# A change to a kernel

A Trainium2 kernel in raw Bass. Each change is traced through the code before it is run; then its result is given, and at the end why.

## The inputs

From the reference program:

~~~python
kernel_name = 'mk_adj_resnorm_d2_adj_r2_01cb90'
~~~

The reference program's inputs, by name, type and shape:

~~~text
x: float32 [128, 128, 128]
adj: float32 [128, 128]
L0_gnn_W1: float32 [256, 128]
L0_gnn_b1: float32 [256]
L0_gnn_g1: float32 [256]
L0_gnn_be1: float32 [256]
L0_gnn_W2: float32 [128, 256]
L0_gnn_b2: float32 [128]
L0_gnn_g2: float32 [128]
L0_gnn_be2: float32 [128]
L1_gnn_Wg0: float32 [128, 128]
L1_gnn_bg0: float32 [128]
L1_gnn_Wg1: float32 [128, 128]
L1_gnn_bg1: float32 [128]
L1_gnn_Wih: float32 [4, 512, 128]
L1_gnn_Whh: float32 [4, 512, 128]
L1_gnn_bih: float32 [4, 512]
L1_gnn_bhh: float32 [4, 512]
~~~

## The kernel

This version passes the check below. Parts that the changes do not touch are left out, as marked.

~~~python
from contextlib import ExitStack
from dataclasses import dataclass
import numpy as np
import concourse.bass as bass
from concourse import mybir
ALU = mybir.AluOpType
ACT = mybir.ActivationFunctionType
AX_X = mybir.AxisListType.X
F32 = mybir.dt.float32
F16 = mybir.dt.float16
P = 128
BANK = 512
CB = BANK // P
GB = 2 * CB
EPS = 1e-5
W_SCALE = 16.0
AGG_SCALE = 16.0
I, F, G, O = range(4)
T_TILE = 16
@dataclass(frozen=True)
class Unit:
# ... lines 22 to 28 left out
    def last(self):
        return self.s == self.p - 1
    @property
    def kept(self):
        return self.p == 4 and self.last
# ... lines 34 to 57 left out
N_EARLY, N_GROUPED = 2 * 16, 28
# ... lines 59 to 70 left out
def late_units():
    order = [Unit(*(int(k) for k in word.split("."))) for word in LATE.split()]
    done = {Unit(1, n, 0) for n in range(N_EARLY)}
    for u in order:
# ... lines 75 to 77 left out
        done.add(u)
# ... lines 79 to 82 left out
UNITS = [Unit(1, n, 0) for n in range(N_EARLY)] + late_units()
NUMBER = {u: n for n, u in enumerate(UNITS)}
GATE0 = [sum(len(u.gates) for u in UNITS[:n]) for n in range(len(UNITS) + 1)]
PART0 = [sum(not u.first for u in UNITS[:n]) for n in range(len(UNITS) + 1)]
HALVES0 = [sum(not u.kept for u in UNITS[:n]) for n in range(len(UNITS) + 1)]
EARLY_RING, LATE_RING = 3, 6
def needs_before(n):
    u = UNITS[n]
    return UNITS[n - 1] in sources(u) or (not u.first and UNITS[n - 1] == Unit(u.p, u.tile, u.s - 1))
def halves_through(n):
    return HALVES0[n + 1]
def gate_bank(q):
    return q % EARLY_RING if q < GATE0[N_GROUPED] else (q - GATE0[N_GROUPED]) % LATE_RING
def gate_before(q):
    first = GATE0[N_GROUPED]
# ... lines 98 to 101 left out
N_SCALARE = 4
# ... lines 103 to 109 left out
def ln_slots():
    moves, lands, turns, stats, moments = {}, {}, {}, {}, {}
    end = len(UNITS) - 1
# ... lines 113 to 118 left out
    for tile in range(P // T_TILE):
        written = max(NUMBER[v] for v in sources(Unit(4, tile, 0)))
        if tile not in MOVED:
            wanted.append((max(written + 2, NUMBER[Unit(4, tile, 0)]), tile))
            continue
# ... lines 124 to 133 left out
            places.append((at, (tile, r)))
            free[tile in MOVED] = at + 1
    for at, piece in sorted(places):
        if piece[1] == 3 or piece[0] not in MOVED:
            put(turns, at, piece)
        put(stats, at + 1, piece)
        if piece[1] >= 2:
            put(moments, at + 1, (piece[0], 0 if piece[1] == 2 else 3))
    return moves, lands, turns, stats, moments
MOVES, LANDS, TURNS, STATS, MOMENTS = ln_slots()
def in_order(table):
    return [piece for n in sorted(table) for piece in table[n]]
MOVE_ORDER, TURN_ORDER, STAT_ORDER, MOMENT_ORDER = (in_order(t) for t in (MOVES, TURNS, STATS, MOMENTS))
assert MOVE_ORDER == in_order(LANDS)
TAIL = MOMENTS[len(UNITS) - 1]
# ... lines 149 to 154 stand in the diff
    parts = {}
    for n in sorted(MOMENTS):
        for piece in MOMENTS[n]:
            if piece in POOLED:
                for k, r in enumerate(moment_rows(piece)):
                    later = (0, 1, 3)[k] if piece[0] + 1 in MOVED else 0
                    parts.setdefault(n + later, []).append((piece, r))
    return parts
def write_slots():
    slots = {}
    move_of = {tile: n for n in MOVES for tile in MOVES[n]}
    for n in sorted(MOMENTS):
        for tile, r in MOMENTS[n]:
            at = n + (3 if r == 3 else 4)
            if r == 0 and move_of.get(tile + 2, at) <= n + 7:
# ... lines 170 to 175 left out
def resnorm_gnn_kernel(nc, x, adj, W1, b1, g1, be1, W2, b2, g2, be2,
# ... lines 177 to 183 left out
    PERIODS = Wih.shape[0]
    NG = 4 * PERIODS
    TILES = P // T_TILE
# ... lines 187 to 190 left out
    with ExitStack() as ctx:
        def sb(name, shape, dt=F32):
            return ctx.enter_context(nc.sbuf_tensor(name, shape, dt))
        def sem(name):
            return ctx.enter_context(nc.semaphore(name))
        ident = sb("ident", [P, P])
# ... lines 197 to 239 left out
        x1_tile = [half.rearrange("p k (t n) -> p (k t) n", n=P) for half in
                   [ring[:, 2 * k:2 * k + 2, :] for k in range(3)] + [slots[:, 10 + 2 * k:12 + 2 * k, :] for k in range(3)]]
        X1_RING = len(x1_tile)
# ... lines 243 to 248 left out
        for n, (p, k) in enumerate((p, k) for p, count in CELLS.items() for k in range(count)):
# ... lines 250 to 256 left out
        RELUS = 4
# ... lines 258 to 263 left out
        w12_rows = blocks[:, 28:32, :]
# ... lines 265 to 280 left out
        end_mv = sb("end_mv", [P, TILES, 5, 4 * CB])
        ps = ctx.enter_context(nc.psum_tensor("ps", [P, 8, BANK], F32))
        OUT = (2, 3, 4, 5)
        U0, Z, H0, U1, GNN = (3, 4), (5, 6), (7, 3), (4, 5), (6, 7)
        TURN = 6
        N_BLOCKED_GROUP = GROUPS - 2
        ld_adj, ld_w12, ld_wg, ld_vec, ld_bg = (
            sem(f"ld_{n}") for n in ("adj", "w12", "wg", "vec", "bg"))
        ld_lstm = [sem(f"ld_lstm{job}") for job in range(W_JOBS)]
        consts_done, prep_pe, prep_dve, dinv_done = (
            sem(n) for n in ("consts_done", "prep_pe", "prep_dve", "dinv_done"))
        w_turned, w_hi_done, w_lo_done = sem("w_turned"), sem("w_hi_done"), sem("w_lo_done")
        x_loaded = [sem(f"x_loaded{k}") for k in range(4)]
        agg_summed, agg_hi_done, agg_lo_done = sem("agg_summed"), sem("agg_hi_done"), sem("agg_lo_done")
        chan_summed, chan_stored, chan_stats = sem("chan_summed"), sem("chan_stored"), sem("chan_stats")
        bn_moments, bn_rstd_done, bn_step, bn_ready = (
            sem("bn_moments"), sem("bn_rstd_done"), sem("bn_step"), sem("bn_ready"))
        ahead_done, eps_added = sem("ahead_done"), sem("eps_added")
        g2_done, counts_set = sem("g2_done"), sem("counts_set")
        relu_done, out_summed, out_stored, out_stats = (
            sem("relu_done"), sem("out_summed"), sem("out_stored"), sem("out_stats"))
        res_loaded = [sem(f"res_loaded{k}") for k in range(4)]
        x1_spilled = [sem(f"x1_spilled{k}") for k in range(4)]
        z_ready, z_turned, y_ready, y_stats, ln_var, ln_step, ln_rstd, ln_offset, x1_ready = (
            sem(n) for n in ("z_ready", "z_turned", "y_ready", "y_stats", "ln_var", "ln_step", "ln_rstd",
                             "ln_offset", "x1_ready"))
        x1_ready_too = sem("x1_ready_too")
        u0_summed, u0_copied = sem("u0_summed"), sem("u0_copied")
        h0_summed, h0_copied = sem("h0_summed"), sem("h0_copied")
        u1_summed, u1_copied = sem("u1_summed"), sem("u1_copied")
        gnn_summed, gnn_hi_done, gnn_lo_done = sem("gnn_summed"), sem("gnn_hi_done"), sem("gnn_lo_done")
        gate_summed, gate_done, cell_part, cell_done, tanh_done, hid_done, hi_done, lo_done = (
            sem(n) for n in ("gate_summed", "gate_done", "cell_part", "cell_done", "tanh_done", "hid_done",
                             "hi_done", "lo_done"))
        x1_loaded = [sem(f"x1_loaded{k}") for k in range(X1_RING)]
# ... lines 316 to 321 stand in the diff
        out_written = [sem(f"out_written{k}") for k in range(X1_RING)]
        def split_weights(job):
            if job < PERIODS:
                return wih[:, :, job * BANK:(job + 1) * BANK]
            return whh[:, :, (job - PERIODS) * BANK:(job - PERIODS + 1) * BANK]
        def wait(eng, semaphore, count):
            if not isinstance(count, int) or count > 0:
                eng.wait_ge(semaphore, count)
        def columns(buffer, u):
            if u.blocked:
                return buffer[:, 0:BANK].rearrange("k (q t b) -> k t q b", q=4, b=CB)
            if u.p == 1:
                return buffer[:, 0:BANK].rearrange("k (t b) -> k t b", b=CB)
            return buffer[:, 0:u.cols].rearrange("k (w b) -> k w b", b=B)
        def gate_columns(buffer, u):
# ... lines 337 to 345 left out
            return hist[:, part, u.times(), :]
        def unit_output(u, part):
            if u.blocked:
                t0 = 32 * (u.tile - N_GROUPED)
                return hist[:, part, t0:t0 + 32, B - 4 * CB:B].rearrange("k t (q b) -> k t q b", b=CB)
            if u.p == 1:
                return hist[:, part, :, u.tile * CB:(u.tile + 1) * CB]
            if u.last:
                return hist[:, part, u.times(), :]
            return columns(hid_bufs[u.p, u.tile % CELLS[u.p]][:, part, :], u)
        def unit_cell(n):
            u = UNITS[n]
            if u.p == 1:
                return acts[:, n % 2, G, :]
            return cell_bufs[u.p, u.tile % CELLS[u.p]][:, 0:u.cols]
# ... lines 361 to 367 stand in the diff
        def _(sp):
            sp.dma_start(adj_n[:], adj).then_inc(ld_adj, 16)
            def load_x(c, slot):
                wait(sp, agg_summed, c - 3)
                sp.dma_start(x_in[:, slot, :].rearrange("p (b d) -> p b d", b=CB),
                             x_rows[:, c * CB:(c + 1) * CB, :]).then_inc(x_loaded[slot], 16)
            for c in range(4):
                load_x(c, c)
            sp.dma_start(bg1_rows, bg1.rearrange("(a n) -> a n", a=1).broadcast_to([P, P])).then_inc(ld_bg, 16)
            sp.dma_start(wg0_sb[:], Wg0).then_inc(ld_wg, 16)
            sp.dma_start(wg1_sb[:], Wg1).then_inc(ld_wg, 16)
            def load_weights(job):
                rows = Wih[job] if job < PERIODS else Whh[job - PERIODS + 1]
                sp.dma_start(lstm_rows[:, 4 * job:4 * job + 4, :], rows.rearrange("(g p) d -> p g d", p=P))\
                    .then_inc(ld_lstm[job], 16)
            for c in range(4, CHUNKS):
                load_x(c, c % 4)
                if c in W_LOAD_AT:
                    load_weights(W_LOAD_AT.index(c))
            def load_residual(g):
                sp.dma_start(res[g % 4], x_rows[:, g * GB:(g + 1) * GB, :]).then_inc(res_loaded[g % 4], 16)
            def spill(g):
                sp.wait_ge(x1_ready, scaled_through(g))
                if g == 0:
                    sp.wait_ge(x1_ready_too, len(VECTOR_ROWS))
                sp.dma_start(x1_rows[:, g * GB:(g + 1) * GB, :], res[g % 4]).then_inc(x1_spilled[g % 4], 16)
            sp.wait_ge(chan_summed, H1 * CHUNKS)
            for g in range(4):
                load_residual(g)
            for g in range(GROUPS):
                spill(g)
                if 2 <= g < GROUPS - 2:
                    sp.wait_ge(x1_spilled[(g - 2) % 4], 16 * ((g - 2) // 4 + 1))
                    sp.wait_ge(u0_summed, 2 * (g - 1))
                    load_residual(g + 2)
            def load_x1(tile):
                sp.dma_start(x1_tile[tile % X1_RING], x1_dram[:, tile * T_TILE:(tile + 1) * T_TILE, :])\
                    .then_inc(x1_loaded[tile % X1_RING], 16)
            for k in range(4):
                sp.wait_ge(x1_spilled[k], 16 * (GROUPS // 4))
            sp.wait_ge(gnn_summed, 2 * GROUPS)
            sp.wait_ge(gate_done, GATE0[N_EARLY])
            for tile in range(X1_RING):
                load_x1(tile)
            def move_rows(tile):
                n = MOVE_ORDER.index(tile)
                for s, done in enumerate((hi_done, lo_done)):
                    sp.wait_ge(done, halves_through(max(NUMBER[v] for v in sources(Unit(4, tile, 0)))))
                    wait(sp, h_added, 16 * (2 * n - 1 + s) if n else 0)
                    for m in range(CB):
                        t = tile * T_TILE + 4 * m
                        sp.dma_start(h_rows[:, s, 3 * m:3 * m + 3, :],
                                     hist[:, s, t:t + 3, :].rearrange("p t b -> p (t b)"),
                                     transpose=True).then_inc(h_moved[s], 16)
            def write_rows(piece):
                if piece in BY_SCALARE:
# ... lines 424 to 429 stand in the diff
                sp.dma_start(
                    out[:, tile * T_TILE:(tile + 1) * T_TILE, :].rearrange(
                        "b (m r) d -> b m r d", r=4)[:, :, rows, :],
                    x1_tile[tile % X1_RING].rearrange("p (m r) d -> p m r d", r=4)[:, :, rows, :])\
                    .then_inc(out_written[tile % X1_RING], 16)
                if piece[1] == 3 and tile + X1_RING < TILES:
                    sp.wait_ge(out_written[tile % X1_RING], 32 * (tile // X1_RING + 1))
                    sp.wait_ge(h_added, 32 * (len(MOVED) - 1))
                    load_x1(tile + X1_RING)
            for n in range(N_EARLY, max(WRITES) + 1):
                for tile in MOVES.get(n, ()):
                    move_rows(tile)
                for piece in WRITES.get(n, ()):
                    write_rows(piece)
            for k in range(X1_RING):
                sp.wait_ge(out_written[k], 32 * len(range(k, TILES, X1_RING)))
        @block.gpsimd
        def _(pool):
            nc.gpsimd.memset(vec_rows, 0.0).then_inc(consts_done, 1)
            nc.gpsimd.memset(ident[:], 0.0).then_inc(consts_done, 1)
# ... lines 450 to 455 left out
            for m, fill in ((off_diagonal, 0.0), (ident, 1.0), (ident16, 1.0)):
# ... lines 457 to 467 left out
            for n, (g, b0, b1) in enumerate(LN_PIECES):
# ... lines 469 to 474 left out
                if n < N_SCALARE:
                    nc.gpsimd.tensor_tensor(mv[:, 2, b0:b1], mv[:, 1, b0:b1], mv[:, 4, b0:b1], ALU.mult)\
                        .then_inc(ln_offset, 1)
                    continue
                if n == N_SCALARE:
                    pool.wait_ge(x1_ready, scaled_through(1))
                for b in range(GB):
                    row = res[g % 4][:, b, :]
                    last = nc.gpsimd.tensor_scalar(row, row, mv[:, 1, b:b + 1], mv[:, 4, b:b + 1],
                                                   ALU.subtract, ALU.mult)
                last.then_inc(x1_ready, 1)
            def add_rows(tile, s):
                n = MOVE_ORDER.index(tile)
                rows = first_rows(x1_tile[tile % X1_RING])
                pool.wait_ge(x1_loaded[tile % X1_RING], 16 * (tile // X1_RING + 1))
                pool.wait_ge(h_moved[s], 16 * CB * (n + 1))
                wait(pool, h_added, 16 * (2 * n + s))
                nc.gpsimd.dma_start(rows, h_rows[:, s, :, :].rearrange("p (m r) d -> p m (r d)", r=3),
                                    accum_op=ALU.add).then_inc(h_added, 16)
            def raise_rows(piece):
                n = MOMENT_ORDER.index(piece)
                tile, rows = piece[0], moment_rows(piece)
                cols = slice(rows.start * CB, rows.stop * CB)
                mv = end_mv[:, tile, :, :]
# ... lines 499 to 505 stand in the diff
                        .then_inc(end_offset, 1)
            def scale_row(piece, r):
                n, tile = MOMENT_ORDER.index(piece), piece[0]
                mv = end_mv[:, tile, :, :]
                pool.wait_ge(end_step, 4 * (n + 1))
                pool.wait_ge(end_rstd, n + 1)
                for m in range(CB):
                    row = x1_tile[tile % X1_RING][:, 4 * m + r, :]
                    k = r * CB + m
                    last = nc.gpsimd.tensor_scalar(row, row, mv[:, 1, k:k + 1], mv[:, 4, k:k + 1],
                                                   ALU.subtract, ALU.mult)
                if r == moment_rows(piece).stop - 1:
                    last.then_inc(end_scaled, 1)
            for n in range(N_EARLY, len(UNITS)):
# ... lines 520 to 524 left out
                    if piece not in MOMENTS.get(n, ()):
                        scale_row(piece, r)
                for piece in MOMENTS.get(n, ()):
                    raise_rows(piece)
                    for part, r in PARTS.get(n, ()):
                        if part == piece:
                            scale_row(piece, r)
        @block.tensor
        def _(pe):
            def keep_busy(bank, times):
                for _ in range(times):
                    nc.tensor.matmul(ps[:, bank, 0:P], ones[:], ones[:], start=True, stop=True)
            pe.wait_ge(consts_done, N_CONSTS - 3)
            keep_busy(3, 3)
            pe.wait_ge(ld_adj, 16)
# ... lines 540 to 552 stand in the diff
                for b in range(CB):
                    last = nc.tensor.matmul(ps[:, c % 2, b * P:(b + 1) * P], x_in[:, c % 4, b * P:(b + 1) * P],
                                            ahatT[:], start=True, stop=True)
                last.then_inc(agg_summed, 1)
            def low(c, h):
                pe.wait_ge(agg_lo_done, c + 1)
                nc.tensor.matmul(ps[:, 2 + 2 * (c % 2) + h, :], w1T[:, 0, h * P:(h + 1) * P], aggT[:, c % 2, 1, :],
                                 start=False, stop=True).then_inc(chan_summed, 1)
            def channels(c):
                pe.wait_ge(agg_hi_done, c + 1)
                wait(pe, chan_stored, H1 * (c - 1))
                acc = [ps[:, 2 + 2 * (c % 2) + h, :] for h in range(H1)]
                hi = aggT[:, c % 2, 0, :]
                for h in range(H1):
                    cols = slice(h * P, (h + 1) * P)
                    nc.tensor.matmul(acc[h], w1T[:, 0, cols], hi, start=True, stop=False)
                    nc.tensor.matmul(acc[h], w1T[:, 1, cols], hi, start=False, stop=False)
                    if c == CHUNKS - 1:
                        low(c, h)
                if c < CHUNKS - 1:
                    for h in range(H1):
                        low(c, h)
            def turn_weights(job):
                pe.wait_ge(ld_lstm[job], 16)
                for j in range(4):
# ... lines 578 to 586 stand in the diff
                if c == 1:
                    pe.wait_ge(prep_dve, RS_STEP)
                if c + 1 < CHUNKS:
                    aggregate(c + 1)
                channels(c)
                if c == 0:
                    pe.wait_ge(ld_vec, 9 * 16)
                    nc.tensor.transpose(ps[:, 6, 0:P], vec_rows, ident[:]).then_inc(prep_pe, 1)
                if c == U1_BIAS_AT:
                    pe.wait_ge(prep_dve, MINUS_C_STEP)
                    pe.wait_ge(ld_wg, 32)
                    nc.tensor.matmul(ps[:, 6, 0:P], minus_c[:, 0, :], wg1_sb[:], start=True, stop=True)\
                        .then_inc(prep_pe, 1)
            pe.wait_ge(prep_dve, PREP_STEPS)
            pe.wait_ge(agg_lo_done, CHUNKS)
# ... lines 602 to 604 left out
            keep_busy(OUT[0], 7)
            def second_layer(c, h):
                if h == 0:
                    wait(pe, out_stored, c + 1 - len(OUT))
                pe.wait_ge(relu_done, RELU_ORDER.index((c, h)) + 1)
                last = nc.tensor.matmul(ps[:, OUT[c % 4], :], w2T[:, h, :], relu1[c % RELUS][:, h, :],
                                        start=(h == 0), stop=(h == H1 - 1))
                if h == H1 - 1:
                    last.then_inc(out_summed, 1)
# ... lines 614 to 619 left out
            keep_busy(H0[0], 8)
            def lstm_unit(n):
                u = UNITS[n]
# ... lines 623 to 629 left out
                def acc(j):
                    return gate_columns(ps[:, gate_bank(GATE0[n] + j), :], u)
                def high_inputs(j):
                    wait(pe, gate_done, gate_before(GATE0[n] + j) + 1)
# ... lines 634 to 640 left out
                def low_inputs(j):
                    last = nc.tensor.matmul(acc(j), weights(wih, j)[0], x_lo, start=False, stop=u.first)
                    if u.first:
                        last.then_inc(gate_summed, 1)
# ... lines 645 to 667 left out
                for j in range(2, len(u.gates)):
                    if n == len(UNITS) - 1 and j == 3:
# ... lines 670 to 676 left out
            def blocked_group(n, g):
                u = UNITS[n]
                def gate(j):
                    return gate_columns(ps[:, gate_bank(GATE0[n] + j), :], u)[:, g, :, :]
# ... lines 681 to 684 left out
                for j in range(len(u.gates)):
                    wait(pe, gate_done, gate_before(GATE0[n] + j) + 1)
# ... lines 687 to 689 left out
                for j in range(len(u.gates)):
                    last = nc.tensor.matmul(gate(j), weights(j, 0), lo, start=False, stop=True)
                    if g == 1:
                        last.then_inc(gate_summed, 1)
            def turn_z(g, busy=(0, 0)):
                for h in range(2):
# ... lines 696 to 701 left out
                    for b in range(CB):
                        last = nc.tensor.transpose(ps[:, Z[h], b * P:(b + 1) * P], z_slot(g)[:, h * CB + b, :],
                                                   ident[:])
                    last.then_inc(z_turned, 1)
                    keep_busy(H0[0], busy[h])
            def mix_u0(g):
                for h in range(2):
# ... lines 709 to 711 left out
                    for b in range(CB):
                        row = h * CB + b
                        if g == 0 and row in VECTOR_ROWS:
                            pe.wait_ge(x1_ready_too, VECTOR_ROWS.index(row) + 1)
                        elif g < 2:
                            pe.wait_ge(x1_ready, scaled_rows(g, row))
                        last = nc.tensor.matmul(ps[:, U0[h], b * P:(b + 1) * P], res[g % 4][:, h * CB + b, :],
                                                adjT[:], start=True, stop=True)
                    last.then_inc(u0_summed, 1)
# ... lines 721 to 727 left out
            def layer_u1(g):
                for h in range(2):
# ... lines 730 to 732 left out
                    for b in range(CB):
                        last = nc.tensor.matmul(ps[:, U1[h], b * P:(b + 1) * P], h0T[:, h * CB + b, :],
                                                wg1_sb[:], start=True, stop=True)
                    last.then_inc(u1_summed, 1)
            def mix_gnn(g):
                for h in range(2):
                    pe.wait_ge(u1_copied, 2 * g + h + 1)
                    if h == 0:
                        wait(pe, y_ready, 2 * min(g + 2, GROUPS - 1) + 2)
                    by_time = ps[:, GNN[h], :].rearrange("p (n b) -> p n b", b=CB)
                    for b in range(CB):
                        last = nc.tensor.matmul(by_time[:, :, b], u1[:, h * CB + b, :], adjT[:],
                                                start=True, stop=True)
                    last.then_inc(gnn_summed, 1)
            def sum_last_residual():
                tile, r = LAST
                pe.wait_ge(x1_loaded[tile % X1_RING], 16 * (tile // X1_RING + 1))
# ... lines 750 to 765 stand in the diff
                last = NUMBER[Unit(4, tile, 3)]
                if r == 3:
                    pe.wait_ge(hid_done, last + 1)
                else:
                    pe.wait_ge(lo_done, halves_through(max(NUMBER[v] for v in sources(Unit(4, tile, 0)))))
                wait(pe, end_added, n - 1)
                for m in range(CB):
                    t = tile * T_TILE + 4 * m + r
                    acc = ps[:, TURN + n % 2, m * P:(m + 1) * P]
                    if r == 3:
                        done = nc.tensor.transpose(acc, acts[:, last % 2, O, m * P:(m + 1) * P], ident[:])
                        continue
                    nc.tensor.matmul(acc, hist[:, 0, t, :], ident16[:], start=True, stop=False)
                    done = nc.tensor.matmul(acc, hist[:, 1, t, :], ident16[:], start=False, stop=True)
                done.then_inc(h_turned, 1)
# ... lines 781 to 806 left out
            for n in range(N_EARLY, len(UNITS)):
                lstm_unit(n)
                if n < len(UNITS) - 1:
# ... lines 810 to 814 left out
        def _(act):
            act.wait_ge(consts_done, N_CONSTS - 3)
            nc.scalar.activation(act_warm[:], ones[:, 0:1], ACT.Sigmoid)
            act.dma_start(w12_rows[:, 0:2, :], W1.rearrange("(j p) d -> p j d", p=P)).then_inc(ld_w12, 16)
            act.dma_start(w12_rows[:, 2:4, :].rearrange("p j d -> p (j d)"), W2).then_inc(ld_w12, 16)
# ... lines 820 to 829 left out
            def store_channels(c):
                for h in range(H1):
                    act.wait_ge(chan_summed, H1 * c + h + 1)
                    nc.scalar.activation(store[:, h, c * BANK:(c + 1) * BANK], ps[:, 2 + 2 * (c % 2) + h, :],
                                         ACT.Identity, bias=vec[:, VB1 + h:VB1 + h + 1],
                                         scale=1.0 / (AGG_SCALE * W_SCALE))\
                        .then_inc(chan_stored, 1)
            def weights_hi(job):
                act.wait_ge(w_turned, job + 1)
                nc.scalar.activation(split_weights(job)[:, 0, :], ps[:, W_BANK[job], :], ACT.Copy,
                                     scale=W_SCALE).then_inc(w_hi_done, 1)
# ... lines 841 to 849 left out
            def relu_half(c, h):
# ... lines 851 to 854 left out
                nc.scalar.activation(relu1[c % RELUS][:, h, :], store[:, h, c * BANK:(c + 1) * BANK], ACT.Relu,
                                     bias=bn_shift[:, h:h + 1], scale=bn_scale[:, h:h + 1])\
# ... lines 857 to 865 left out
            def gates(n, js=range(4)):
                u = UNITS[n]
                for j, gate in enumerate(u.gates):
                    if j not in js:
                        continue
                    q = GATE0[n] + j
                    act.wait_ge(gate_summed, q + 1)
                    if j == 0 and n >= 2:
                        before = UNITS[n - 2]
                        if before.kept:
                            act.wait_ge(h_turned, TURN_ORDER.index((before.tile, 3)) + 1)
# ... lines 877 to 879 left out
                    nc.scalar.activation(acts[:, n % 2, gate, 0:u.cols], ps[:, gate_bank(q), 0:u.cols],
                                         ACT.Tanh if gate == G else ACT.Sigmoid,
                                         bias=gate_bias[:, row:row + 1], scale=1.0 / W_SCALE)\
                        .then_inc(gate_done, 1)
            def tanh_cell(n):
                act.wait_ge(cell_done, n + 1)
                nc.scalar.activation(tanh_c[:, n % 2, 0:UNITS[n].cols], unit_cell(n), ACT.Tanh)\
                    .then_inc(tanh_done, 1)
            def affine_z(g, cols=slice(0, GCOLS)):
                z = slots[:, g, cols]
                nc.scalar.activation(z, z, ACT.Identity, bias=bn_shift[:, H1:H1 + 1],
                                     scale=bn_scale[:, H1:H1 + 1]).then_inc(z_ready, 1)
            def x1_scale(n):
                g, b0, b1 = LN_PIECES[n]
                act.wait_ge(ln_offset, n + 1)
                for b in range(b0, b1):
                    if g == 0 and b in VECTOR_ROWS:
                        continue
                    row = res[g % 4][:, b, :]
                    nc.scalar.activation(row, row, ACT.Identity, bias=ln_mv[:, g % 2, 2, b:b + 1],
                                         scale=ln_mv[:, g % 2, 4, b:b + 1]).then_inc(x1_ready, 1)
# ... lines 901 to 904 left out
            def hidden_hi(n):
                u = UNITS[n]
# ... lines 907 to 938 left out
                    hidden_hi(n)
            def end_scale(tile, r):
                piece = (tile, 3 if r == 3 else 0)
                act.wait_ge(end_offset, BY_SCALARE.index(piece) + 1)
                for m in range(CB):
                    row = x1_tile[tile % X1_RING][:, 4 * m + r, :]
                    k = r * CB + m
                    last = nc.scalar.activation(row, row, ACT.Identity, bias=end_mv[:, tile, 2, k:k + 1],
                                                scale=end_mv[:, tile, 4, k:k + 1])
                if r == moment_rows(piece).stop - 1:
                    last.then_inc(end_scaled_act, 1)
            for n in range(N_GROUPED, len(UNITS)):
                gates(n)
                tanh_cell(n)
                if n in SCALES:
# ... lines 954 to 959 stand in the diff
            def step(instruction):
                instruction.then_inc(prep_dve, 1)
                steps[0] += 1
            def link(instruction):
                step(instruction)
                dve.wait_ge(prep_dve, steps[0])
            rsum, deg, dinv = (small[:, k:k + 1] for k in (0, 3, 4))
            dve.wait_ge(consts_done, N_CONSTS - 2)
            dve.wait_ge(ld_adj, 16)
            link(nc.vector.tensor_tensor(tmp_pp[:], adj_n[:], off_diagonal[:], ALU.mult))
            link(nc.vector.reduce_sum(rsum, tmp_pp[:], AX_X))
            dve.wait_ge(prep_pe, 1)
            step(nc.vector.scalar_tensor_tensor(deg, ps[:, 1, 0:1], 1.0, rsum, ALU.add, ALU.add))
            assert steps[0] == DEG_STEP
            dve.wait_ge(consts_done, N_CONSTS)
            link(nc.vector.tensor_tensor(a_norm[:], adj_n[:], ident[:], ALU.add))
            dve.wait_ge(prep_pe, 2)
            step(nc.vector.tensor_copy(adjT[:], ps[:, 0, 0:P]))
            dve.wait_ge(dinv_done, 1)
            link(nc.vector.tensor_scalar(tmp_pp[:], a_norm[:], dinv, None, ALU.mult))
            assert steps[0] == SCALED_STEP
            dve.wait_ge(prep_pe, 3)
            step(nc.vector.tensor_scalar(ahatT[:], ps[:, 4, 0:P], dinv, AGG_SCALE, ALU.mult, ALU.mult))
            assert steps[0] == AHAT_STEP
            dve.wait_ge(prep_pe, 4)
            link(nc.vector.tensor_scalar(w1T[:, 0, :], ps[:, 7, 0:H1 * P], W_SCALE, None, ALU.mult))
            step(nc.vector.scalar_tensor_tensor(w1T[:, 1, :], ps[:, 7, 0:H1 * P], W_SCALE, w1T[:, 0, :],
                                                ALU.mult, ALU.subtract))
            assert steps[0] == W1T_STEP
            def agg_lo(c):
                dve.wait_ge(agg_hi_done, c + 1)
                nc.vector.tensor_tensor(aggT[:, c % 2, 1, :], ps[:, c % 2, :], aggT[:, c % 2, 0, :], ALU.subtract)\
# ... lines 992 to 994 left out
            dve.wait_ge(prep_pe, 5)
# ... lines 996 to 999 left out
            dve.wait_ge(prep_pe, 6)
            link(nc.vector.tensor_copy(vec[:], ps[:, 6, 0:P]))
            assert steps[0] == VEC_STEP
            for b in range(CB):
                step(nc.vector.tensor_scalar(minus_c[:, b, :], row_sums[:], vec[:, VBG0:VBG0 + 1], -1.0,
                                             ALU.mult, ALU.mult))
            assert steps[0] == MINUS_C_STEP
            step(nc.vector.tensor_tensor(gate_bias[:], vec[:, VIH:VIH + NG], vec[:, VHH:VHH + NG], ALU.add))
            def u1_biases():
                dve.wait_ge(ld_bg, 16)
                dve.wait_ge(prep_pe, 7)
                for b in range(CB):
                    step(nc.vector.tensor_tensor(u1_bias[:, b, :], bg1_rows, ps[:, 6, 0:P], ALU.subtract))
# ... lines 1013 to 1016 left out
            def aggregate_ahead(k):
# ... lines 1018 to 1026 left out
                nc.vector.tensor_scalar(entry[:, 2:3], entry[:, 2:3], float(AHEAD * BANK), EPS * B * P, ALU.mult,
                                        ALU.add).then_inc(eps_added, 1)
            def weights_lo(job):
                dve.wait_ge(w_hi_done, job + 1)
                parts = split_weights(job)
                nc.vector.scalar_tensor_tensor(parts[:, 1, :], ps[:, W_BANK[job], :], W_SCALE, parts[:, 0, :],
                                               ALU.mult, ALU.subtract).then_inc(w_lo_done, 1)
# ... lines 1034 to 1043 left out
            def minus_mean(k):
                dve.wait_ge(bn_moments, k + 1)
                mean = mean_var[:, k, 0:1]
                if k < H1:
                    step_done = nc.vector.scalar_tensor_tensor(minus_mean_g[:, k:k + 1], mean, -1.0,
                                                               vec[:, VG1 + k:VG1 + k + 1], ALU.mult, ALU.mult)
                else:
                    step_done = nc.vector.scalar_tensor_tensor(minus_mean_g[:, k:k + 1], mean, vec[:, VB2:VB2 + 1],
                                                               minus_g2[:], ALU.add, ALU.mult)
                step_done.then_inc(bn_step, 1)
            def batch_norm(k, gamma, beta):
                cols = slice(k, k + 1)
                dve.wait_ge(bn_rstd_done, k + 1)
                nc.vector.tensor_tensor(bn_scale[:, cols], vec[:, gamma:gamma + 1], bn_rstd[:, cols], ALU.mult)\
                    .then_inc(bn_ready, 1)
                dve.wait_ge(bn_step, k + 1)
                nc.vector.scalar_tensor_tensor(bn_shift[:, cols], minus_mean_g[:, cols], bn_rstd[:, cols],
                                               vec[:, beta:beta + 1], ALU.mult, ALU.add).then_inc(bn_ready, 1)
# ... lines 1062 to 1075 left out
            def store_out(c):
                nc.vector.tensor_scalar(store[:, 0, c * BANK:(c + 1) * BANK], ps[:, OUT[c % 4], :],
                                        vec[:, VB2:VB2 + 1], None, ALU.add).then_inc(out_stored, 1)
            for c in range(CHUNKS):
                out_statistics(c)
                if c == 1:
                    nc.vector.tensor_scalar(minus_g2[:], vec[:, VG2:VG2 + 1], -1.0, None, ALU.mult)\
# ... lines 1083 to 1093 left out
                if c in W_LO_AT:
                    weights_lo(W_LO_AT.index(c))
            for job in range(W_FIRST, W_JOBS - 1):
                weights_lo(job)
            def cell(n):
                u = UNITS[n]
                i, f, gg = (acts[:, n % 2, gate, 0:u.cols] for gate in (I, F, G))
                dve.wait_ge(gate_done, GATE0[n] + 2)
                if u.first:
                    nc.vector.tensor_tensor(unit_cell(n), i, gg, ALU.mult).then_inc(cell_done, 1)
                    return
                c = unit_cell(n)
                nc.vector.tensor_tensor(gg, i, gg, ALU.mult).then_inc(cell_part, 1)
                if n == len(UNITS) - 1:
                    end_moments(BY_SCALARE[1])
                dve.wait_ge(gate_done, GATE0[n] + 3)
                nc.vector.tensor_tensor(c, f, c, ALU.mult).then_inc(cell_part, 1)
                dve.wait_ge(cell_part, 2 * PART0[n] + 2)
                nc.vector.tensor_tensor(c, gg, c, ALU.add).then_inc(cell_done, 1)
            def hidden(n):
                u = UNITS[n]
                hid = acts[:, n % 2, O, 0:u.cols]
                dve.wait_ge(gate_done, GATE0[n + 1])
                dve.wait_ge(tanh_done, n + 1)
                nc.vector.tensor_tensor(hid, hid, tanh_c[:, n % 2, 0:u.cols], ALU.mult).then_inc(hid_done, 1)
            def hidden_hi(n):
                u = UNITS[n]
                dve.wait_ge(hid_done, n + 1)
                nc.vector.tensor_copy(unit_output(u, 0), columns(acts[:, n % 2, O, :], u)).then_inc(hi_done, 1)
            def hidden_lo(n):
                u = UNITS[n]
                dve.wait_ge(hi_done, halves_through(n))
                nc.vector.tensor_tensor(unit_output(u, 1), columns(acts[:, n % 2, O, :], u), unit_output(u, 0),
                                        ALU.subtract).then_inc(lo_done, 1)
            def residual(g, h):
# ... lines 1129 to 1131 left out
                nc.vector.tensor_tensor(y, ps[:, Z[h], :], y, ALU.add).then_inc(y_ready, 1)
            def moments(stats, mv, steps, steps_before, var_done, sign=1.0):
                (even, even_m2), (odd, odd_m2) = ((stats[:, :, k], stats[:, :, k + 1]) for k in (1, 4))
                diff, mean, m2, var = (mv[:, k, :] for k in range(4))
                nc.vector.tensor_tensor(diff, even, odd, ALU.subtract).then_inc(steps, 1)
                nc.vector.scalar_tensor_tensor(m2, even_m2, P * EPS, odd_m2, ALU.add, ALU.add).then_inc(steps, 1)
                dve.wait_ge(steps, steps_before + 1)
                nc.vector.scalar_tensor_tensor(mean, diff, -0.5 * sign, even, ALU.mult,
                                               ALU.add if sign > 0 else ALU.subtract).then_inc(steps, 1)
                nc.vector.scalar_tensor_tensor(var, diff, 0.25, diff, ALU.mult, ALU.mult).then_inc(steps, 1)
                dve.wait_ge(steps, steps_before + 4)
                nc.vector.scalar_tensor_tensor(var, m2, 1.0 / P, var, ALU.mult, ALU.add).then_inc(var_done, 1)
            def x1_moments(n):
# ... lines 1145 to 1151 left out
                moments(ln_stats[:, b0:b1, :], ln_mv[:, g % 2, :, b0:b1], ln_step, 4 * n, ln_var,
                        sign=-1.0 if n < N_SCALARE else 1.0)
            def x1_scale():
                dve.wait_ge(ln_rstd, 2)
                dve.wait_ge(ln_step, 8)
                for b in VECTOR_ROWS:
                    row = res[0][:, b, :]
                    nc.vector.tensor_scalar(row, row, ln_mv[:, 0, 1, b:b + 1], ln_mv[:, 0, 4, b:b + 1],
                                            ALU.add, ALU.mult).then_inc(x1_ready_too, 1)
# ... lines 1161 to 1164 left out
            def bias_u1(g, h):
                dve.wait_ge(u1_summed, 2 * g + h + 1)
                nc.vector.tensor_tensor(u1[:, h * CB:(h + 1) * CB, :].rearrange("p b n -> p (b n)"), ps[:, U1[h], :],
                                        turned[:, BANK:2 * BANK], ALU.add).then_inc(u1_copied, 1)
            def gnn_lo(g):
                for h in range(2):
                    dve.wait_ge(gnn_hi_done, 2 * g + h + 1)
                    nc.vector.scalar_tensor_tensor(gnn16(g)[:, 1, h, :], ps[:, GNN[h], :], 0.0,
                                                   gnn16(g)[:, 0, h, :], ALU.max, ALU.subtract)\
                        .then_inc(gnn_lo_done, 1)
            def end_add(tile, r):
                n = TURN_ORDER.index((tile, r))
                rows = x1_tile[tile % X1_RING].rearrange("p (m r) d -> p r m d", r=4)[:, r, :, :]
                dve.wait_ge(h_turned, n + 1)
                dve.wait_ge(x1_loaded[tile % X1_RING], 16 * (tile // X1_RING + 1))
                nc.vector.tensor_tensor(rows, ps[:, TURN + n % 2, :].rearrange("p (m d) -> p m d", m=CB), rows,
                                        ALU.add).then_inc(end_added, 1)
            def end_row_stats(tile, r):
                rows = x1_tile[tile % X1_RING].rearrange("p (m r) d -> p r m d", r=4)[:, r, :, :]
                if (tile, r) not in TURN_ORDER:
                    dve.wait_ge(h_added, 32 * (MOVE_ORDER.index(tile) + 1))
                elif (tile, r) != LAST:
                    dve.wait_ge(end_added, TURN_ORDER.index((tile, r)) + 1)
# ... lines 1188 to 1194 stand in the diff
                n = MOMENT_ORDER.index(piece)
                tile, rows = piece[0], moment_rows(piece)
                dve.wait_ge(end_stats_done, CB * (STAT_ORDER.index((tile, rows.stop - 1)) + 1))
# ... lines 1198 to 1213 stand in the diff
            residual(0, 1)
            x1_moments(1)
            residual(1, 0)
            residual(1, 1)
            x1_scale()
            x1_moments(2)
            x1_moments(3)
            relu_h0(0, 0)
            relu_h0(0, 1)
            for g in range(GROUPS):
                if g + 2 < GROUPS:
                    residual(g + 2, 0)
                    residual(g + 2, 1)
                if g > 0:
                    relu_h0(g, 0)
# ... lines 1229 to 1249 left out
            end = len(UNITS) - 1
            for n in range(N_GROUPED, len(UNITS)):
# ... lines 1252 to 1255 left out
                if delayed and not UNITS[n - 1].kept:
                    hidden_lo(n - 1)
                if n < end:
                    for tile, r in STATS.get(n, ()):
                        if (tile, r) in TURN_ORDER:
# ... lines 1261 to 1269 left out
                if not UNITS[n].kept:
                    hidden_hi(n)
                if n == end - 1:
                    end_row_stats(*BY_SCALARE[1])
            end_row_stats(*TAIL[0])
            end_moments(TAIL[0])
            end_row_stats(*LAST)
            end_moments(LAST)
            end_scale(*LAST)
# ... lines 1279 to 1308 left out
~~~

## The check

Each version is built for the chip and then run in the instruction-level simulator with its race detector on. The run must end, and the outputs must be finite and agree with the reference within bounds. A version can fail by a data race, a semaphore race, a deadlock, NaN or inf, wrong values, a read of memory that it has not written, or a refusal by the build. The simulator fills memory that was never written with NaN and refuses most reads of bytes that still belong to an earlier tile.

## Change 1, to the kernel above

~~~diff
--- before.py
+++ after.py
@@ -149,6 +149,7 @@
 LAST = TAIL[-1]
 BY_SCALARE, BY_VECTOR = [(6, 0), (5, 3), (6, 3)], [LAST]
 assert MOMENT_ORDER[-3:] == BY_SCALARE[1:] + [LAST]
+BY_ACT = 3
 POOLED = [piece for piece in MOMENT_ORDER if piece not in BY_SCALARE and piece not in BY_VECTOR]
 SCALES = {max(n for n in STATS if (6, 2) in STATS[n]) + 2 + r: (6, r) for r in range(3)}
 def scale_slots():
@@ -316,6 +317,7 @@
         h_moved = [sem(f"h_moved{s}") for s in range(2)]
         h_added = sem("h_added")
         end_offset, end_scaled_act, last_summed = sem("end_offset"), sem("end_scaled_act"), sem("last_summed")
+        last_row_scaled = sem("last_row_scaled")
         h_turned, end_added, end_stats_done, end_step, end_var, end_rstd, end_scaled, tail_scaled = (
             sem(n) for n in ("h_turned", "end_added", "end_stats_done", "end_step", "end_var", "end_rstd",
                              "end_scaled", "tail_scaled"))
@@ -361,7 +363,7 @@
         def first_rows(buffer):
             return buffer.rearrange("p (m r) n -> p m (r n)", r=4)[:, :, 0:3 * P]
         def last_acc(m, count=1):
-            bank = TURN + TURN_ORDER.index(LAST) % 2 if m < 2 else gate_bank(GATE0[len(UNITS) - 1] - 1)
+            bank = TURN + TURN_ORDER.index(LAST) % 2 if m < BY_ACT else gate_bank(GATE0[len(UNITS) - 1] - 1)
             return ps[:, bank, m * P:(m + count) * P]
         block = ctx.enter_context(nc.Block())
         @block.sync
@@ -424,6 +426,7 @@
                     sp.wait_ge(end_scaled_act, BY_SCALARE.index(piece) + 1)
                 elif piece in BY_VECTOR:
                     sp.wait_ge(tail_scaled, BY_VECTOR.index(piece) + 1)
+                    sp.wait_ge(last_row_scaled, 1)
                 else:
                     sp.wait_ge(end_scaled, POOLED.index(piece) + 1)
                 tile, rows = piece[0], slice(moment_rows(piece).start, moment_rows(piece).stop)
@@ -499,7 +502,7 @@
                 pool.wait_ge(end_var, n + 1)
                 nc.gpsimd.tensor_tensor(mv[:, 4, cols], mv[:, 3, cols], minus_half[:, 0:CB * len(rows)], ALU.pow)\
                     .then_inc(end_rstd, 1)
-                if piece in BY_SCALARE:
+                if piece in BY_SCALARE or piece == LAST:
                     pool.wait_ge(end_step, 4 * (n + 1))
                     pool.wait_ge(end_rstd, n + 1)
                     nc.gpsimd.tensor_tensor(mv[:, 2, cols], mv[:, 1, cols], mv[:, 4, cols], ALU.mult)\
@@ -540,13 +543,9 @@
             nc.tensor.matmul(ps[:, 1, 0:1], adj_n[:], ones[:, 0:1], start=True, stop=True).then_inc(prep_pe, 1)
             pe.wait_ge(consts_done, N_CONSTS)
             nc.tensor.transpose(ps[:, 0, 0:P], adj_n[:], ident[:]).then_inc(prep_pe, 1)
-            keep_busy(3, 5)
+            keep_busy(3, 2)
             pe.wait_ge(prep_dve, SCALED_STEP)
             nc.tensor.transpose(ps[:, 4, 0:P], tmp_pp[:], ident[:]).then_inc(prep_pe, 1)
-            pe.wait_ge(ld_w12, 32)
-            for j in range(4):
-                last = nc.tensor.transpose(ps[:, 7, j * P:(j + 1) * P], w12_rows[:, j, :], ident[:])
-            last.then_inc(prep_pe, 1)
             def aggregate(c):
                 pe.wait_ge(x_loaded[c % 4], 16 * (c // 4 + 1))
                 wait(pe, agg_lo_done, c - 1)
@@ -578,9 +577,13 @@
                     last = nc.tensor.transpose(ps[:, W_BANK[job], j * P:(j + 1) * P],
                                                lstm_rows[:, job * 4 + j, :], ident[:])
                 last.then_inc(w_turned, 1)
-            keep_busy(3, 1)
+            keep_busy(3, 2)
             pe.wait_ge(prep_dve, AHAT_STEP)
             aggregate(0)
+            pe.wait_ge(ld_w12, 32)
+            for j in range(4):
+                last = nc.tensor.transpose(ps[:, 7, j * P:(j + 1) * P], w12_rows[:, j, :], ident[:])
+            last.then_inc(prep_pe, 1)
             nc.tensor.matmul(ps[:, 5, 0:P], ones[:], adjT[:], start=True, stop=True).then_inc(prep_pe, 1)
             pe.wait_ge(prep_dve, W1T_STEP)
             for c in range(CHUNKS):
@@ -750,16 +753,16 @@
                 pe.wait_ge(end_added, len(TURN_ORDER) - 2)
                 pe.wait_ge(gate_done, GATE0[len(UNITS) - 1])
                 rows = x1_tile[tile % X1_RING].rearrange("p (m r) d -> p r m d", r=4)[:, r, :, :]
-                for m in (0, 2):
-                    nc.tensor.matmul(last_acc(m, 2).rearrange("p (m d) -> p m d", d=P), ident[:], rows[:, m:m + 2, :],
-                                     start=True, stop=False)
+                for m, count in ((0, BY_ACT), (BY_ACT, CB - BY_ACT)):
+                    nc.tensor.matmul(last_acc(m, count).rearrange("p (m d) -> p m d", d=P), ident[:],
+                                     rows[:, m:m + count, :], start=True, stop=False)
             def sum_last_hidden():
                 n = len(UNITS) - 1
                 pe.wait_ge(hid_done, n + 1)
                 for m in range(CB):
                     done = nc.tensor.matmul(last_acc(m), acts[:, n % 2, O, m * P:(m + 1) * P], ident[:],
-                                            start=False, stop=(m % 2 == 1))
-                    if m % 2 == 1:
+                                            start=False, stop=(m >= BY_ACT - 1))
+                    if m >= BY_ACT - 1:
                         done.then_inc(last_summed, 1)
             def turn_h(tile, r):
                 n = TURN_ORDER.index((tile, r))
@@ -954,6 +957,12 @@
                     end_scale(*SCALES[n])
             for piece in BY_SCALARE[1:]:
                 end_scale(*piece)
+            tile, r = LAST
+            k = r * CB + BY_ACT
+            act.wait_ge(end_offset, len(BY_SCALARE) + 1)
+            nc.scalar.activation(x1_tile[tile % X1_RING][:, 4 * BY_ACT + r, :], last_acc(BY_ACT), ACT.Identity,
+                                 bias=end_mv[:, tile, 2, k:k + 1], scale=end_mv[:, tile, 4, k:k + 1])\
+                .then_inc(last_row_scaled, 1)
         @block.vector
         def _(dve):
             steps = [0]
@@ -1188,7 +1197,7 @@
                 for m in range(CB):
                     row = rows[:, m, :]
                     if (tile, r) == LAST:
-                        dve.wait_ge(last_summed, 1 + m // 2)
+                        dve.wait_ge(last_summed, 1 + m // BY_ACT)
                         row = last_acc(m)
                     nc.vector.bn_stats(end_stats[:, tile % 2, r, m, :], row).then_inc(end_stats_done, 1)
             def end_moments(piece):
@@ -1198,16 +1207,18 @@
                 cols = slice(rows.start * CB, rows.stop * CB)
                 moments(end_stats[:, tile % 2, :, :, :].rearrange("p r m s -> p (r m) s")[:, cols, :],
                         end_mv[:, tile, :, cols], end_step, 4 * n, end_var,
-                        sign=-1.0 if piece in BY_SCALARE else 1.0)
+                        sign=-1.0 if piece in BY_SCALARE or piece == LAST else 1.0)
             def end_scale(tile, r):
                 n = MOMENT_ORDER.index((tile, r))
                 dve.wait_ge(end_step, 4 * (n + 1))
                 dve.wait_ge(end_rstd, n + 1)
                 for m in range(CB):
+                    if m == BY_ACT:
+                        continue
                     row = x1_tile[tile % X1_RING][:, 4 * m + r, :]
                     k = r * CB + m
                     last = nc.vector.tensor_scalar(row, last_acc(m), end_mv[:, tile, 1, k:k + 1],
-                                                   end_mv[:, tile, 4, k:k + 1], ALU.subtract, ALU.mult)
+                                                   end_mv[:, tile, 4, k:k + 1], ALU.add, ALU.mult)
                 last.then_inc(tail_scaled, 1)
             residual(0, 0)
             x1_moments(0)
~~~

### Trace

1. The hunks in order.
- `BY_ACT = 3`, a new constant.
- New semaphore `last_row_scaled`.
- `last_acc`: the bank split moves from `m < 2` to `m < 3`.
- SP `write_rows`: an extra wait `last_row_scaled >= 1` for LAST.
- Pool `raise_rows`: LAST also gets `mv[:, 2] = mv[:, 1] * mv[:, 4]` and one more `end_offset` increment.
- PE prologue: `keep_busy` counts change; the `ld_w12` wait and four transposes into bank 7 move behind `aggregate(0)`; touches `prep_pe`.
- `sum_last_residual`: groups (0, 3) and (3, 1).
- `sum_last_hidden`: `stop` and `last_summed` at m >= 2.
- ACT: a new activation reads `last_acc(3)`, writes row 15 of the last x1 tile, increments `last_row_scaled`.
- DVE: `last_summed` wait uses `m // 3`; sign -1 for LAST; `end_scale` skips m = 3 and uses `ALU.add`.

2. Does `prep_pe` keep its numbering? Before: degree matmul 1, adj transpose 2, `tmp_pp` transpose 3, w12 transposes 4, row-sum matmul into bank 5 is 5. After: `aggregate(0)` increments `agg_summed`, not `prep_pe`, so the w12 transposes are still 4 and bank 5 still 5. DVE's `dve.wait_ge(prep_pe, 4)` still guards the bank 7 reads.

3. Is there a cycle in the prologue? PE waits `prep_dve >= AHAT_STEP`; DVE reaches that step after `prep_pe >= 3` and `dinv_done`, before it waits for 4. `aggregate(0)` needs `x_loaded[0]`, and `wait(pe, agg_lo_done, -1)` is skipped. `ld_w12` comes from two ACT DMAs issued after only `consts_done`. PE then posts 4 and 5, and waits `W1T_STEP`, which needs only 4. `aggregate(0)` writes bank 0 after AHAT_STEP, which follows the `adjT` copy from bank 0 as before. Bank 7 is written while ACT may read bank 0: different banks. The shorter `keep_busy` writes only bank 3. No wait was removed, one was moved together with its transposes.

4. The accumulators. Call A = `TURN + TURN_ORDER.index(LAST) % 2` (6 or 7) and B = `gate_bank(GATE0[end] - 1)`, a late-ring bank 0 to 5. Columns: m = 0, 1, 2 are A[0:384]; m = 3 is B[384:512]. The residual matmuls are A[0:384] with `start=True` (N = 384, inside a bank) and B[384:512] with `start=True`. The moving operand `rows[:, 0:3, :]` has shape [128, 3, 128], the output is rearranged the same. Newly touched are A[256:384]; `pe.wait_ge(end_added, len(TURN_ORDER) - 2)` frees the whole of bank A from its earlier `end_add`, and `gate_done >= GATE0[end]` frees B.

5. Accumulation flags. Each bank sees one `start=True`. The Trainium skill, PSUM — Partial Sum Buffer, states that the first-matmul flag clears the bits of the bank and a later matmul without it adds where its bit is set. The residual matmul sets the bits for A[0:384] and B[384:512]; the hidden matmuls m = 0, 1, 2 add into A, m = 3 into B. `stop` is true at m = 2 (last into A) and m = 3 (last into B). Every column read was written.

6. `last_summed`. Increments: m = 2 gives 1, m = 3 gives 2. DVE waits 1 + m // 3: 1, 1, 1, 2. After count 1, DVE reads bank A while PE writes only bank B. The same page states that matmuls start and complete in program order, so the increment on m = 2 covers m = 0 and 1. Count 2 precedes the read of B.

7. The sign. In `moments`, sign -1 gives `diff * 0.5 - even` = -(even + odd)/2, minus the mean. DVE `end_scale` now computes (acc + (-mean)) * rstd, the same value as before. Pool writes `mv[:, 2]` = -mean * rstd; ACT computes acc * rstd + bias with k = 3 * 4 + 3 = 15, inside `cols` 12:16 if LAST has r = 3; `sum_last_hidden` and `end_scale(*LAST)` treat it as the kept step. LAST is not in POOLED, so no subtract-form `scale_row` sees the negated mean.

8. Is overwriting `mv[:, 2]` (m2) safe? DVE last reads m2 in the `var` instruction that increments `end_var`; Pool passes `end_var >= n + 1` first. It reads `mv[:, 1]` after `end_step >= 4 * (n + 1)` and its own `mv[:, 4]` after `end_rstd >= n + 1`. DVE `end_scale` reads planes 1 and 4 only, so the write to plane 2 meets no concurrent reader.

9. `end_offset` counts. BY_SCALARE has three pieces; the assert puts (5,3), (6,3), LAST at the end of MOMENT_ORDER, with (6,0) before them. Pool increments 1, 2, 3 and now 4 for LAST, each behind a wait on `end_rstd` of its own piece. ACT waits for 4. Does Pool call `raise_rows(LAST)`? LAST is in `MOMENTS[len(UNITS) - 1]` and the loop runs to that n, so yes. The earlier ACT waits for 1, 2, 3 are unchanged.

10. The new ACT read of bank B. Chain: PE m = 3, `last_summed` 2, DVE `bn_stats` on B, `end_stats_done`, `end_moments(LAST)` waits for all four of LAST's stats, `end_var`, Pool, `end_offset` 4, ACT. So both the PE write and DVE's read of B complete before it. At that time DVE `end_scale` reads m = 0, 1, 2, all in bank A; the skip at m = 3 keeps DVE out of B. A is 6 or 7, B is at most 5: no bank collision. Any PE instruction after `sum_last_hidden` lies in lines left out.

11. The new ACT write of `x1_tile[...][:, 12 + r, :]`. Its earlier reader is the residual matmul, which completes before hidden m = 3 by matmul order, and so before `last_summed` 2. Its earlier writer `load_x1` was waited on by PE through `x1_loaded`. DVE writes rows r, 4 + r, 8 + r; ACT writes 12 + r: disjoint. The ACT neighbour before it, `end_scale(6, 3)`, writes tile 6's slot; LAST is another tile, and tiles 6 and 7 map to slots 0 and 1.

12. The output DMA. SP waits `tail_scaled >= 1`, now attached to m = 2, the last DVE instruction, and `last_row_scaled >= 1`. All four rows are covered. No cycle: ACT's wait depends on DVE and Pool work that needs nothing from ACT after its final gates, `tanh_cell` having come earlier in the ACT stream.

13. Legality. ACT reads PSUM fp32 and writes SBUF with [128, 1] bias and scale. Pool touches only `end_mv`. One more semaphore; the kernel has about a hundred, and the Trainium skill, Trainium Kernel Development and Optimization, gives 256 per NeuronCore. No new memory.

14. No fault follows from the printed lines. The riskiest new access is the ACT read of `last_acc(BY_ACT)` beside DVE's reads of bank A; `act.wait_ge(end_offset, len(BY_SCALARE) + 1)` orders it after the stats, and `if m == BY_ACT: continue` keeps the engines in separate banks. The version should pass.

Verdict before the run: it passes the check (chance of passing: 88 in 100).

### Result

The version passed the check. It also gave the right result on a Trainium2 chip.

## Why change 1 passed

A near version failed with a data race:

~~~text
PsumBankConflict: PSUM bank conflict (core 0): Activation READ(ps) and the earlier DVE READ(ps) both use PSUM bank 0, partitions 0-31, and nothing orders them: the earlier instruction is DVE instruction #1373 and engine Activation is only synchronized with DVE instructions through #1370.
[cut]
~~~

From that version to this one:

~~~diff
--- before.py
+++ after.py
@@ -364,5 +364,5 @@
             return buffer.rearrange("p (m r) n -> p m (r n)", r=4)[:, :, 0:3 * P]
         def last_acc(m, count=1):
-            bank = TURN + TURN_ORDER.index(LAST) % 2 if m // 2 != BY_ACT // 2 else gate_bank(GATE0[len(UNITS) - 1] - 1)
+            bank = TURN + TURN_ORDER.index(LAST) % 2 if m < BY_ACT else gate_bank(GATE0[len(UNITS) - 1] - 1)
             return ps[:, bank, m * P:(m + count) * P]
         block = ctx.enter_context(nc.Block())
@@ -754,7 +754,7 @@
                 pe.wait_ge(gate_done, GATE0[len(UNITS) - 1])
                 rows = x1_tile[tile % X1_RING].rearrange("p (m r) d -> p r m d", r=4)[:, r, :, :]
-                for m in (0, 2):
-                    nc.tensor.matmul(last_acc(m, 2).rearrange("p (m d) -> p m d", d=P), ident[:], rows[:, m:m + 2, :],
-                                     start=True, stop=False)
+                for m, count in ((0, BY_ACT), (BY_ACT, CB - BY_ACT)):
+                    nc.tensor.matmul(last_acc(m, count).rearrange("p (m d) -> p m d", d=P), ident[:],
+                                     rows[:, m:m + count, :], start=True, stop=False)
             def sum_last_hidden():
                 n = len(UNITS) - 1
@@ -762,6 +762,6 @@
                 for m in range(CB):
                     done = nc.tensor.matmul(last_acc(m), acts[:, n % 2, O, m * P:(m + 1) * P], ident[:],
-                                            start=False, stop=(m % 2 == 1))
-                    if m % 2 == 1:
+                                            start=False, stop=(m >= BY_ACT - 1))
+                    if m >= BY_ACT - 1:
                         done.then_inc(last_summed, 1)
             def turn_h(tile, r):
@@ -1198,5 +1198,5 @@
                     row = rows[:, m, :]
                     if (tile, r) == LAST:
-                        dve.wait_ge(last_summed, 1 + m // 2)
+                        dve.wait_ge(last_summed, 1 + m // BY_ACT)
                         row = last_acc(m)
                     nc.vector.bn_stats(end_stats[:, tile % 2, r, m, :], row).then_inc(end_stats_done, 1)
~~~

The change holds because ScalarE and VectorE finish LAST in different PSUM banks. The new activation reads `last_acc(BY_ACT)` after `act.wait_ge(end_offset, len(BY_SCALARE) + 1)`. Through Pool, that wait reaches back only to `end_moments(LAST)`. DVE's `end_scale` reads m = 0, 1, 2 afterwards, and nothing orders those reads against ACT.

The rule comes from the Trainium skill, PSUM — Partial Sum Buffer: two engines in one bank and quadrant at once collide, two readers and disjoint columns included. The message applies the same rule. `if m < BY_ACT` keeps it: m = 0, 1, 2 lie in bank 6 or 7, and m = 3 lies alone in the gate bank.

The near version tested `m // 2 != BY_ACT // 2`, which put m = 2 and m = 3 in the gate bank, bank 0 in the message. Skipping m = 3 did not keep DVE out. ACT was synchronized through #1370 and the conflict is with #1373, three instructions later. That fits the `var` instruction followed by m = 0, 1, 2, so the pair is likely DVE's scaling of m = 2 and the new activation. The kernel before the change split the banks the same way, but DVE alone read those accumulators.

The trace in hindsight. Step 10 decided it: it followed the wait chain to ACT, then placed DVE's remaining reads, m = 0, 1, 2, in the other bank. Step 14 credits `if m == BY_ACT: continue` with separating the engines; the near version has that skip too and failed, so `m < BY_ACT` is needed with it. Steps 4, 7 and 11 assumed that LAST is (7, 3) and last in `TURN_ORDER`, which the left-out lines set. Step 10 left open the PE work after `sum_last_hidden`. The race detector found no fault at these places.

To carry over. When part of a PSUM evacuation moves to a second engine, list the bank of every read that either engine makes after their last common wait. Disjoint columns and read-only access do not separate two engines inside one bank and quadrant.
